# Audio tower: patch embedding, eight-head attention and routed expert MLP

A Trainium2 kernel in raw Bass, and a series of changes to it. Each change is traced through the code, then its result is given.

Body i runs 72 steps: PE issues the scores of item i, the maximum matmuls 48 steps ahead, the weighings, and the tasks of `FILLS`, which prepare item i + 2, turn the row maxima of items i + 1 and i, and finish item i - 1. In the bodies between the first and the last, the fills take turns in one PSUM bank: `bank_free` waits on `s_free` until the fill before has been emptied by the scalar engine (at `EMPTY_AT`) or by the vector engine (PROJ and RANK). Queries and keys are split into three bf16 parts, stored to DRAM and loaded back as rows of `q_rows` and `k_rows`, and two further query rows carry the negated row maximum. Semaphores such as `s_exp`, `s_max`, `s_mrow`, `s_turn` and `s_o` order the engines. After the bodies, `run_slots` runs the expert layers over slots of routed rows.

## The inputs

The reference program's inputs, by name, type and shape:

~~~text
x: float32 [16, 750, 23]
L0_tok_W: float32 [128, 115]
L0_tok_b: float32 [128]
L0_tok_gamma: float32 [128]
L0_tok_beta: float32 [128]
L0_attn_Wq: float32 [128, 128]
L0_attn_bq: float32 [128]
L0_attn_Wk: float32 [128, 128]
L0_attn_bk: float32 [128]
L0_attn_Wv: float32 [128, 128]
L0_attn_bv: float32 [128]
L0_attn_Wo: float32 [128, 128]
L0_attn_bo: float32 [128]
L0_ffn_Wr: float32 [128, 8]
L0_ffn_br: float32 [8]
L0_ffn_W1: float32 [8, 128, 512]
L0_ffn_b1: float32 [8, 512]
L0_ffn_W2: float32 [8, 512, 128]
L0_ffn_b2: float32 [8, 128]
~~~

## The kernel

This version passes the check below. Parts that the changes do not touch are left out, as marked.

~~~python
import concourse.bass as bass
from concourse import mybir
from contextlib import ExitStack
def audio_tower(
    nc: bass.Bass,
    x_t: bass.AP,
    tok_w: bass.AP,
    tok_b: bass.AP,
    gamma: bass.AP,
    beta: bass.AP,
    wq: bass.AP,
    bq: bass.AP,
    wk: bass.AP,
    bk: bass.AP,
    wv: bass.AP,
    bv: bass.AP,
    wo: bass.AP,
    bo: bass.AP,
    wr: bass.AP,
    br: bass.AP,
    w1: bass.AP,
    b1: bass.AP,
# ... lines 23 to 25 left out
):
# ... lines 27 to 29 left out
    ALU = mybir.AluOpType
    ACT = mybir.ActivationFunctionType
    AX = mybir.AxisListType
    FEAT, B, T = x_t.shape
    TAPS, D = tok_w.shape
    CONTEXT = TAPS // FEAT
    L = T - CONTEXT + 1
    HALF = L // 2
    H = 8
    DH = D // H
    NT = -(-L // D)
    LP = NT * D
    LAST = L - (NT - 1) * D
    GH = 4
    QUAD = 32
    E, _, HID = w1.shape
    JH = HID // D
    EPS = 1e-5
    SCALE = DH ** -0.5
    NTOK = B * L
    CAP = (-(-NTOK // D) + 1) * D
    DEAD = E * CAP
    SLOTS = (NTOK + E * (D - 1)) // D
    ROUND = 6
    EARLY = ((B - 1) * L - E * (D - 1)) // D // ROUND * ROUND
    assert SLOTS <= 128
    FAR = 1 << 20
    ROW = 2 * D + 4
    ID, GATE = 2 * D, 2 * D + 1
    Q_PARTS = (0, 0, 1, 1, 0, 2)
    K_PARTS = (0, 1, 0, 1, 2, 0)
    KR = len(Q_PARTS) * DH
    KM = KR + 2
    WIDE_Q = 512
    NARROW_Q = L - WIDE_Q
    WIDE_STEPS = NT * GH
    HALF_STEPS = WIDE_STEPS + NT * GH // 2
    STEPS = 2 * HALF_STEPS
    HALF_GROUPS = 2 * NT
    GROUPS = 2 * HALF_GROUPS
    LEAD = 48
    WEIGH_AT = (8, 11, 15, 19, 24, 27, 31, 32, 34, 36, 38, 39)
    OUT_AT = (28, 41)
    LN1_AT = (13, 14, 16, 19, 20, 21)
    LN2_AT = (30, 32, 33, 34, 36, 37)
    GATE_AT, H_AT = 55, (14, 20)
    T_AT, INV_AT, MULT_AT, BACK_AT, REST_AT = (40, 41, 0, 6), (53, 7), (54, 8), (9, 12), (16, 24)
    ROUTE_AT = (42, 43, 44, 46, 48, 51)
    RANK_AT = (57, 58, 59, 66, 69)
    LOAD1_AT = (20, 22, 24, 26, 29, 30, 35, 36, 38, 39, 41, 42)
    LOAD0_AT = (69, 71, 73, 75, 77, 78, 80, 82, 83, 86, 87, 89)
    SCATTER_AT = (0, 2, 4, 6, 9, 11)
    N_ST, N_MX, N_P = 3, 3, 3
    WIDE = 16
    CHUNKS = ((0, 1), (1, 3), (3, 6), (6, 9), (9, 12), (12, B))
    SPAN = B * T - (CONTEXT - 1)
    q_dram = nc.dram_tensor("q_parts_dram", (D, 3, L), bf16).ap()
    k_dram = nc.dram_tensor("k_parts_dram", (D, 3, L), bf16).ap()
    rows_dram = nc.dram_tensor("routed_rows_dram", (DEAD + D, ROW), fp32).ap()
    out_rows = out.rearrange("b t d -> (b t) d")
    ctx = ExitStack()
    with ctx:
        def sb(name, shape, dt=fp32):
            return ctx.enter_context(nc.sbuf_tensor(name, shape, dt))
        def sem(name):
            return ctx.enter_context(nc.semaphore(name))
        seq = sb("seq", [128, B * LP])
        RING, QW = N_P * GH * WIDE_Q, H * LP // 2
# ... lines 98 to 105 left out
        merged = arena[:, RING + 2 * QW + LP:RING + 2 * QW + 2 * LP]
        k_rows = [sb(f"k_rows{n}", [KM, H, L], bf16) for n in range(2)]
        values = [sb(f"values{n}", [128, NT, H, 32]) for n in range(3)]
        q_full, k_full = sb("q_full", [128, L]), sb("k_full", [128, L])
        q_rest, k_rest = sb("q_rest", [128, L]), sb("k_rest", [128, L])
        q_part, k_part = sb("q_part", [128, 3, L], bf16), sb("k_part", [128, 3, L], bf16)
        h_t = sb("h_t", [128, LP])
        h_cur = sb("h_cur", [128, NT, D])
        xn_t = sb("xn_t", [128, LP])
        o_un = sb("o_un", [128, 2, LP])
        wo_t, bv_all, bo_t = (o_un[:, 0, D * n:D * (n + 1)] for n in range(3))
        merged_t = sb("merged_t", [128, LP])
        rows = sb("rows", [128, NT, ROW])
        half_max = sb("half_max", [128, H // 2 * NT, 4])
        neg_max = sb("neg_max", [128, H * NT])
        max_parts = sb("max_parts", [128, 2, 2, GH, NT], bf16)
        max_rows = [sb(f"max_rows{g}", [QUAD + GH * NT, D], bf16) for g in range(2)]
        stats = sb("stats", [128, NT, 6])
        mv = sb("mv", [128, NT, 2])
        var_eps = sb("var_eps", [128, NT])
        m_diff, m_both, m_ss, m_half, m_mean, m_var = (sb(f"m_{n}", [128, NT]) for n in ("diff", "both", "ss", "half", "mean", "var"))
        n_diff, n_both, n_ss, n_half, n_mean, n_var = (sb(f"n_{n}", [128, NT]) for n in ("diff", "both", "ss", "half", "mean", "var"))
        rstd = sb("rstd", [128, NT])
        stats2 = sb("stats2", [128, NT, 6])
        mv2 = mv
        var_eps2 = sb("var_eps2", [128, NT])
        rstd2 = sb("rstd2", [128, NT])
        by_tok = sb("by_tok", [128, 2, LP])
        tok_w_sb, mean_w, bo_bc = by_tok[0:TAPS, 0, 0:D], by_tok[:, 0, D:2 * D], by_tok[:, 0, 2 * D:3 * D]
        bn_stats = by_tok[:, 1, 0:2 * B * 6].rearrange("p (n k) -> p n k", k=6)
        r_den = sb("r_den", [128, 2, LP // QUAD])
        logits = sb("logits", [128, NT, E])
# ... lines 138 to 172 left out
        W_ALL = B1 + JH
        w_sb = seq[:, 0:E * W_ALL].rearrange("p (e n) -> p e n", e=E)
        W_LAST = -(-E * W_ALL // LP)
# ... lines 176 to 190 left out
        def of_ring(first, n):
            return p_ring[:, first:first + n]
# ... lines 193 to 198 left out
        N_W = len(slot_w)
        FRONT_BANKS, TAIL_BANKS = (0, 1, 2, 3, 4, 5, 6, 7), (7, 0, 1, 2, 3, 4, 5)
        psum = ctx.enter_context(nc.psum_tensor("psum", [128, 8, 512], fp32))
# ... lines 202 to 254 left out
        s_fx = sem("s_fx")
        s_fxt = sem("s_fxt")
        s_f1 = sem("s_f1")
        s_fr = sem("s_fr")
        s_fw = sem("s_fw")
        s_f2 = sem("s_f2")
        s_fb = sem("s_fb")
        s_fy = sem("s_fy")
        s_cw = sem("s_cw")
        s_cp = sem("s_cp")
        s_ca = sem("s_ca")
        s_cv = sem("s_cv")
        s_apart_v = sem("s_apart_v")
        s_apart_p = sem("s_apart_p")
        FIRST_LOOP = 1
        FILLS = (("HTOK", 0, 6), ("HTOK", 1, 10), ("PROJ", 0, 12), ("PROJ", 1, 21), ("MAX1", 0, 27), ("XNT", 0, 35),
                 ("XNT", 1, 36), ("Q", 0, 41), ("Q", 1, 45), ("K", 0, 48), ("K", 1, 52), ("V", 0, 56),
                 ("RANK", 0, 58), ("MAX0", 0, 63), ("V", 1, 69))
        EMPTY_AT = {("HTOK", 0): 7, ("HTOK", 1): 11, ("MAX1", 0): 27, ("XNT", 0): 35, ("XNT", 1): 36,
                    ("Q", 0): (41, 43), ("Q", 1): (45, 46), ("K", 0): (49, 50), ("K", 1): (53, 54), ("V", 0): 56,
                    ("MAX0", 0): 63, ("V", 1): 71}
        STAGE = {"V": 2, "MAX1": 0, "HTOK": 2, "XNT": 2, "PROJ": -1, "Q": 2, "MAX0": 1, "K": 2, "RANK": -1}
        def live(i, ahead):
            return not isinstance(i, int) or 0 <= i + ahead < B
        def fills_before(i):
            def count(n):
                return sum(0 <= n + STAGE[name] < B for name, *_ in FILLS)
            if isinstance(i, int):
                return sum(count(n) for n in range(-2, i))
            return (i - FIRST_LOOP) * len(FILLS) + sum(count(n) for n in range(-2, FIRST_LOOP))
        def fill(i, task, part):
            k = 0
            for name, p, _ in FILLS:
                if (name, p) == (task, part):
                    return fills_before(i) + (k + 1)
                k += live(i, STAGE[name])
        def bank(i, task, part):
            n = fill(i, task, part) - fills_before(i) - 1
            if is_body(i, FIRST_BODY):
                return psum[:, n % len(FRONT_BANKS), :]
            if is_body(i, LAST_BODY):
                return psum[:, TAIL_BANKS[n % len(TAIL_BANKS)], :]
            return misc
        def bank_free(engine, i, task, part):
            ahead = {FIRST_BODY: len(FRONT_BANKS), LAST_BODY: len(TAIL_BANKS)}.get(i, 1)
            wait(engine, s_free, max(fill(i, task, part) - ahead, fills_before(i)))
        def in_turn(engine, i, task, part):
            if is_body(i, FIRST_BODY) or is_body(i, LAST_BODY):
                wait(engine, s_free, fill(i, task, part) - 1)
        def scores(i, s):
            return i * STEPS + (s + 1)
        def maximum_of(i, s):
            return (i, s + LEAD) if s + LEAD < STEPS else (i + 1, s + LEAD - STEPS)
        def run_bodies(engine, body):
            for i in range(-2, FIRST_LOOP):
                body(i, i % 2)
            for i in range(FIRST_LOOP, B + 1):
                body(i, i % 2)
        def run_slots(engine, ahead, turn, behind=None):
            for s in range(2 * ROUND):
                turn(s, s % ROUND, s // ROUND)
                if behind and s % ROUND == ROUND - 1:
                    behind(s // ROUND)
            rounds = (SLOTS - ahead) // ROUND
            with engine.Fori(2, rounds) as v:
                for u in range(ROUND):
                    turn(v * ROUND + u, u, v)
            for s in range(rounds * ROUND, SLOTS):
                turn(s, s % ROUND, s // ROUND)
        ROUTES, RANKS, MERGED = 6, 4, 4
        TABLES, EARLIES = 12, 10
        TURNS = 10
        def ln_done(b):
            return 3 + (b - 1) if b > 0 else 0
        def ln_p_done(b):
            return 3 + (b - 1) * (MERGED + 3) if b > 0 else 0
        def ln2_p_done(r):
            return r * (MERGED + 4)
        def later(s, n, r, k):
            return s + k, (n + k) % ROUND, r + (n + k) // ROUND
        FIRST_BODY, LAST_BODY = -2, B
        def is_body(i, number):
            return isinstance(i, int) and i == number
        def norm_rows(ops, dst, src, mean_var, r_root, counter):
            for t in range(NT):
                last = ops.tensor_scalar(dst(t), src(t), mean_var[:, t, 0:1], r_root[:, t:t + 1],
                                         ALU.subtract, ALU.mult)
            last.then_inc(counter, 1)
        def split(engine, ops, counts, i, name):
            full, rest, part, k = {"Q": (q_full, q_rest, q_part, 0), "K": (k_full, k_rest, k_part, 3)}[name]
            done = (i + 2) * 6 + k
            engine.wait_ge(s_free, fill(i, name, 1))
            ops.tensor_tensor(rest[:, :], full[:, :], part[:, 0, :], ALU.subtract).then_inc(s_split, 1)
            wait_apart(engine, s_split, done + 1, counts)
            ops.tensor_scalar(part[:, 1, :], rest[:, :], 1.0, None, ALU.mult).then_inc(s_split, 1)
            engine.wait_ge(s_split, done + 2)
            ops.tensor_tensor(part[:, 2, :], rest[:, :], part[:, 1, :], ALU.subtract).then_inc(s_split, 1)
        def pad_regions(engine, experts):
            engine.wait_ge(s_tab, 1)
            for e in experts:
                first = engine.value_load(pad_i[0:1, e:e + 1], min_val=0, max_val=DEAD - D)
                engine.dma_start(rows_dram[bass.ds(first, D), :], pad_row[:, :]).then_inc(s_pad, 16)
        def wait(engine, semaphore, value):
            if not isinstance(value, int) or value > 0:
                engine.wait_ge(semaphore, value)
        def wait_apart(engine, semaphore, value, counts):
            engine.wait_ge(semaphore, value)
            engine.sem_inc(counts, 1)
        def kn(kt):
            return LAST if kt == NT - 1 else D
        def step_of(s):
            g, r = s // HALF_STEPS, s % HALF_STEPS
            if r < WIDE_STEPS:
                return g, True, r // GH, r % GH
            return g, False, (r - WIDE_STEPS) // 2, (r - WIDE_STEPS) % 2 * 2
        def last_step_of(G):
            g, n = G // HALF_GROUPS, G % HALF_GROUPS
            return HALF_STEPS * g + (GH * n + GH - 1 if n < NT else WIDE_STEPS + 2 * (n - NT) + 1)
        def weighed_before(i, g, wide, kt):
            first = i * GROUPS + g * HALF_GROUPS
            if not wide:
                return first + NT // 2 + kt // 2 + 1
            return first + kt - 2 if kt >= N_P else first - NT + 2 * kt + 2
        def load_patches(engine, c, low, high):
            t0, t1 = CHUNKS[c][0] * T, min(CHUNKS[c][1] * T, SPAN)
            taps = bass.AP(x_t.tensor, x_t.offset + low * B * T + t0, [[B * T, high - low], [1, CONTEXT], [1, t1 - t0]])
            engine.dma_start(patches[CONTEXT * low:CONTEXT * high, t0:t1], taps)\
                  .then_inc((s_frames if low == 0 else s_rest)[c], 16)
        def load_tok_w(engine, low, high):
            engine.dma_start(tok_w_sb[CONTEXT * low:CONTEXT * high, :],
                             tok_w.rearrange("(k f) d -> f k d", f=FEAT)[low:high, :, :]).then_inc(s_tokw, 16)
        nc.disable_value_cache = True
        block = ctx.enter_context(nc.Block())
        @block.sync
        def _(sp):
# ... lines 390 to 398 left out
            for j in range(GH):
                sp.dma_start(wo_wr[QUAD * j:QUAD * (j + 1), 0:D],
                             wo.rearrange("(g j c) d -> j g c d", g=2, j=GH)[j, :, :, :]).then_inc(s_const, 16)
                sp.dma_start(bv_sb[QUAD * j:QUAD * (j + 1), :],
                             bv.rearrange("(g j c) -> j g c", g=2, j=GH)[j, :, :].unsqueeze(2)).then_inc(s_const, 16)
            sp.wait_ge(s_pool_c, 2)
            sp.dma_start(rows_dram[DEAD:DEAD + D, :], pad_row[:, :]).then_inc(s_pad, 16)
            def load_parts(par, g, name, wanted, i, steps):
                dst, src, parts = {"Q": (q_rows, q_dram, Q_PARTS), "K": (k_rows, k_dram, K_PARTS)}[name]
                for n, part in enumerate(parts):
                    if part in wanted:
                        step = next(steps)
                        if 0 <= i + step // STEPS < B:
                            sp.wait_ge(s_st, scores(i, step))
                        sp.dma_start(dst[par][DH * n:DH * (n + 1), GH * g:GH * (g + 1), 0:L],
                                     src[64 * g:64 * (g + 1), part, :].rearrange("(h j) t -> j h t", j=DH))\
                          .then_inc(s_ld[g], 16)
            def store_q(i, parts):
                for part in parts:
                    if part == 0:
                        sp.wait_ge(s_free, fill(i, "Q", 1))
                    else:
                        sp.wait_ge(s_split, (i + 2) * 6 + part + 1)
                    sp.dma_start(q_dram[:, part, :], q_part[:, part, :]).then_inc(s_q_w, 16)
            def store_k(i, part):
                if part == 0:
                    sp.wait_ge(s_free, fill(i, "K", 1))
                else:
                    sp.wait_ge(s_split, (i + 2) * 6 + part + 4)
                sp.dma_start(k_dram[:, part, :], k_part[:, part, :]).then_inc(s_k_w[part], 16)
            def load_first_heads(i, par):
                sp.wait_ge(s_q_w, (i + 2) * 48 + 48)
                steps = iter(LOAD0_AT)
                load_parts(par, 0, "Q", (0, 1, 2), i, steps)
                for part in range(3):
                    if is_body(i, FIRST_BODY) and part > 0:
                        store_k(i, part)
                for part in range(3):
                    sp.wait_ge(s_k_w[part], (i + 2) * 16 + 16)
                    load_parts(par, 0, "K", (part,), i, steps)
            def body(i, par):
                if live(i, 1):
                    wait(sp, s_st, i * STEPS if live(i, -1) else 0)
                    load_parts(1 - par, 1, "Q", (0, 1, 2), i, iter(LOAD1_AT))
                if live(i, 0):
                    sp.wait_ge(s_free, fill(i, "MAX1", 0))
                    for n in range(2):
                        sp.dma_start(q_rows[par][KR + n:KR + n + 1, GH:H, :],
                                     max_rows[1][QUAD * n:QUAD * n + GH * NT, :]).then_inc(s_mrow, 16)
                if live(i, 1):
                    load_parts(1 - par, 1, "K", (0, 1, 2), i, iter(LOAD1_AT[6:]))
                if isinstance(i, int) and i == W_LAST + 2:
                    sp.wait_ge(s_ln2, W_LAST + 1)
                    sp.dma_start(w_sb[:, :, W1:W1 + HID], w1.rearrange("e p n -> p e n")).then_inc(s_w, 16)
                    for e in range(E):
                        sp.dma_start(w_sb[:, e, W2:W2 + HID].rearrange("p (j n) -> p j n", j=JH),
                                     w2[e].rearrange("(j p) n -> p j n", p=128)).then_inc(s_w, 16)
                    sp.dma_start(w_sb[:, :, B2:B2 + D], b2.partition_broadcast(128)).then_inc(s_w, 16)
                    sp.dma_start(w_sb[:, :, B1:B1 + JH], b1).then_inc(s_w, 16)
                if live(i, 2):
                    wait(sp, s_ld[1], (i + 2) * 192)
                    store_q(i, range(3 if is_body(i, FIRST_BODY) else 1))
                    store_k(i, 0)
                if live(i, 1):
                    sp.wait_ge(s_free, fill(i, "MAX0", 0))
                    for n in range(2):
                        sp.dma_start(q_rows[1 - par][KR + n:KR + n + 1, 0:GH, :],
                                     max_rows[0][QUAD * n:QUAD * n + GH * NT, :]).then_inc(s_mrow, 16)
                if live(i, 2):
                    if not is_body(i, FIRST_BODY):
                        store_q(i, (1, 2))
                        store_k(i, 1)
                        store_k(i, 2)
                    if live(i, 0):
                        sp.wait_ge(s_st, scores(i, HALF_STEPS - 1))
                    load_first_heads(i, par)
            run_bodies(sp, body)
            def load_slot(s, n, r):
                if not isinstance(r, int) or r > 0:
                    sp.wait_ge(s_fy, s - (ROUND - 1))
                first = sp.value_load(slot_r_i[0:1, bass.ds(s, 1)], min_val=0, max_val=DEAD)
                sp.dma_start(slot_rows[n][:, :], rows_dram[bass.ds(first, D), :]).then_inc(s_in[n], 16)
            sp.wait_ge(s_pv, B * GROUPS)
# ... lines 482 to 500 left out
        def _(pool):
# ... lines 502 to 544 left out
            def merge(st, parts, out_var, counter, done):
# ... lines 546 to 557 left out
                pool.wait_ge(counter, done + 4)
            def body(i, par):
                if live(i, -2):
                    scatter(i, i - 2)
                if live(i, 2):
# ... lines 563 to 574 left out
                    if is_body(i, FIRST_BODY):
                        pool.wait_ge(s_cv, 2)
                    pool.wait_ge(s_free, fill(i, "HTOK", 1))
                    nc.gpsimd.tensor_tensor(h_wr[:, b % 4, :, :], h_wr[:, b % 4, :, :],
                                            row_c[:, :].unsqueeze(1).to_broadcast([128, NT, E]), ALU.add)
# ... lines 580 to 621 left out
            def store_slot(s, n, r):
                wait_apart(pool, s_fy, s + 1, s_apart_p)
                pool.indirect_dma_start(
                    out=out_rows,
                    out_offset=bass.IndirectOffsetOnAxis(ap=slot_id[:, n:n + 1], axis=0),
                    in_=slot_y[n][:, :], in_offset=None, bounds_check=NTOK - 1, oob_is_err=False)\
                    .then_inc(s_out[n], 16)
            run_slots(pool, 0, store_slot)
        @block.scalar
        def _(act):
# ... lines 632 to 641 left out
            def normed(b, k):
                last = nc.scalar.activation(h_t[:, HALF * k:HALF * (k + 1)], seq[:, bass.ds(b * LP + HALF * k, HALF)],
                                            ACT.Identity, bias=bn_shift[:, 0:1], scale=bn_scale[:, 0:1])
                if k == 1:
                    last.then_inc(s_ht, 1)
            normed(0, 0)
            normed(0, 1)
            def copy_out(i, name, part, dst):
                act.wait_ge(s_misc, fill(i, name, part))
                in_turn(act, i, name, part)
                if name == "HTOK":
                    nc.scalar.copy(h_wr[:, (i + 2) % 4, 3 * part:3 * (part + 1), :].rearrange("p t e -> p (t e)"),
                                   bank(i, name, part)[:, 3 * D:3 * D + 3 * E])
                nc.scalar.copy(dst, bank(i, name, part)[:, 0:3 * D]).then_inc(s_free, 1)
            def max_out(i, b, g, name):
                act.wait_ge(s_misc, fill(i, name, 0))
                wait(act, s_mrow, (b - 1) * 64 + 32 * (g + 1) if not isinstance(b, int) or b > 0 else 0)
                for n in range(2):
                    last = nc.scalar.copy(max_rows[g][QUAD * n:QUAD * n + GH * NT, :], misc_b[QUAD * n:QUAD * n + GH * NT, 0:D])
                last.then_inc(s_free, 1)
            def q_or_k(i, name, half, k):
                full, part, bias, scale = {"Q": (q_full, q_part, bq4, SCALE), "K": (k_full, k_part, bk_sb, 1.0)}[name]
                dst = (full[:, :] if k == 0 else part[:, 0, :])[:, HALF * half:HALF * (half + 1)]
                if k == 0:
                    act.wait_ge(s_misc, fill(i, name, half))
                    in_turn(act, i, name, half)
                    if name == "Q":
                        wait(act, s_q_w, (i + 2) * 48)
                    else:
                        for n in range(3):
                            wait(act, s_k_w[n], (i + 2) * 16)
                last = nc.scalar.activation(dst, bank(i, name, half)[:, 0:HALF], ACT.Identity, bias=bias[:, 0:1], scale=scale)
                if k == 1:
                    last.then_inc(s_free, 1)
            def values_out(i, k):
                act.wait_ge(s_misc, fill(i, "V", k))
                in_turn(act, i, "V", k)
                nc.scalar.copy(values[(i + 2) % 3][:, 3 * k:3 * (k + 1), :, 0:DH],
                               bank(i, "V", k)[:, 0:3 * D].rearrange("p (t h d) -> p t h d", t=3, h=H)).then_inc(s_free, 1)
            def constants():
                act.wait_ge(s_cp, 2)
                nc.scalar.copy(wo_t, st_bank[0][:, 0:D]).then_inc(s_ca, 1)
                act.wait_ge(s_cp, 3)
                nc.scalar.copy(wo_wr[:, D:D + E], st_bank[2][:, 0:E])
                nc.scalar.copy(bo_t, mx_bank[0][:, 0:D]).then_inc(s_ca, 1)
            def body(i, par):
                if is_body(i, FIRST_BODY + 1):
                    constants()
                for s in range(STEPS):
# ... lines 691 to 702 left out
                    for p, at in ((0, OUT_AT[0]), (1, OUT_AT[1]), (2, HALF_STEPS + OUT_AT[0]), (3, OUT_AT[1] - HALF_STEPS)):
                        b, ahead = (i, 0) if p < 3 else (i - 1, -1)
                        if s == at and live(i, ahead):
# ... lines 706 to 708 left out
                            first, n = ((0, WIDE_Q), (WIDE_Q, NARROW_Q))[p % 2]
                            nc.scalar.copy(o_un[:, p // 2, first:first + n], o_bank[:, 0:n]).then_inc(s_o, 1)
                    if s == EMPTY_AT["MAX1", 0] and live(i, 0):
                        max_out(i, i, 1, "MAX1")
# ... lines 713 to 732 left out
            def relu(s, n):
                act.wait_ge(s_f1, s + 1)
                act.wait_ge(s_fw, s + 1)
                if not isinstance(s, int) or s >= 2:
                    act.wait_ge(s_f2, s - 1)
                for k in range(JH):
                    last = nc.scalar.activation(slot_ht[n % 2][:, D * k:D * (k + 1)],
                                                psum[:, 2 + n % 2, D * k:D * (k + 1)], ACT.Relu,
                                                bias=slot_w[n % N_W][:, B1 + k:B1 + k + 1])
                last.then_inc(s_fr, 1)
            def xt_evac(s, n):
                act.wait_ge(s_fx, s + 1)
                if not isinstance(s, int) or s >= 2:
                    act.wait_ge(s_f1, s - 1)
                nc.scalar.copy(slot_xt[n % 2][:, :], psum[:, n % 2, 0:D]).then_inc(s_fxt, 1)
            def act_turn(s, n, r):
                if not isinstance(s, int) or s + 1 < SLOTS:
                    xt_evac(s + 1, n + 1)
                relu(s, n)
# ... lines 752 to 754 left out
        def _(dve):
# ... lines 756 to 793 left out
            dve.wait_ge(s_pool_c, 2)
            def layer_stats(k, tiles_of, st, counter):
                op = nc.vector.bn_stats(st[:, k, :], tiles_of[:, k, 0:D])
                if k == NT - 1:
                    op.then_inc(counter, 1)
            def layer_moments(st, mean_var, out_var, counter, done):
                wait_apart(dve, counter, done + 1, s_apart_v)
                for t in range(NT):
                    last = nc.vector.bn_aggr(mean_var[:, t, :], st[:, t, :])
                last.then_inc(counter, 1)
                dve.wait_ge(counter, done + 2)
                nc.vector.tensor_scalar(out_var[:, :], mean_var[:, :, 1], EPS, None, ALU.add).then_inc(counter, 1)
            def maxima(b, g, n):
                k = 3 * g
                n_g = GH * NT
                full = neg_max[:, n_g * g:n_g * (g + 1)].rearrange("p (u t a) -> p u a t", u=2, a=2)
                high, low = (max_parts[:, g, part, :, :].rearrange("p (u a) t -> p u a t", a=2) for part in range(2))
                if n == 0:
                    dve.wait_ge(s_red, b * STEPS + HALF_STEPS * (g + 1))
                    nc.vector.tensor_reduce(neg_max[:, n_g * g:n_g * (g + 1)].rearrange("p (n a) -> p n a", a=2),
                                            half_max[:, n_g // 2 * g:n_g // 2 * (g + 1), :].rearrange("p n (c a) -> p n a c", c=2),
                                            AX.X, ALU.max, negate=True).then_inc(s_max, 1)
                elif n == 1:
                    dve.wait_ge(s_max, b * 6 + (k + 1))
                    nc.vector.tensor_copy(high, full).then_inc(s_max, 1)
                else:
                    dve.wait_ge(s_max, b * 6 + (k + 2))
                    nc.vector.tensor_tensor(low, full, high, ALU.subtract).then_inc(s_max, 1)
            def turn(r, g, k):
                first = LP // 2 * k
                dve.wait_ge(s_o, r * 4 + 2 * g + 1 + k)
                nc.vector.transpose(by_tok[:, g, first:first + LP // 2], o_un[:, g, first:first + LP // 2])\
                  .then_inc(s_turn, 1)
            def inverse(r, g):
                dve.wait_ge(s_turn, r * TURNS + 4 * g + 2)
                nc.vector.reciprocal(r_den[:, g, :], by_tok[:, g, :].rearrange("p (n c) -> p n c", c=QUAD)[:, :, DH])\
                  .then_inc(s_turn, 1)
            def normalise(r, g):
                dve.wait_ge(s_turn, r * TURNS + 4 * g + 3)
                nc.vector.tensor_tensor(
                    merged.rearrange("p (n c) -> p n c", c=QUAD)[:, :, DH * g:DH * (g + 1)],
                    by_tok[:, g, :].rearrange("p (n c) -> p n c", c=QUAD)[:, :, 0:DH],
                    r_den[:, g, :].unsqueeze(2).to_broadcast([128, LP // QUAD, DH]), ALU.mult).then_inc(s_turn, 1)
            def turn_back(r, k):
                dve.wait_ge(s_turn, r * TURNS + 8)
                first = LP // 2 * k
                nc.vector.transpose(merged_t[:, first:first + LP // 2], merged[:, first:first + LP // 2]).then_inc(s_turn, 1)
            def constants():
                dve.wait_ge(s_cp, 2)
                nc.vector.tensor_tensor(bo_all[:, :], bo_bc[:, :], st_bank[1][:, 0:D], ALU.add).then_inc(s_cv, 1)
                dve.wait_ge(s_cp, 4)
                nc.vector.tensor_copy(row_c[:, :], mx_bank[1][:, 0:E]).then_inc(s_cv, 1)
            def residual(i, r, k):
                dve.wait_ge(s_misc, fill(i, "PROJ", k))
                in_turn(dve, i, "PROJ", k)
                if k == 0:
# ... lines 850 to 854 left out
                nc.vector.tensor_tensor(
                    rows[:, 3 * k:3 * (k + 1), 0:D], both[:, :, 0:D],
                    seq[:, bass.ds(r * LP + 3 * D * k, 3 * D)].rearrange("p (t d) -> p t d", t=3), ALU.add)\
                    .then_inc(s_free, 1)
            def per(a):
                return a[:, :].unsqueeze(2).to_broadcast([128, NT, E])
# ... lines 861 to 883 left out
            def ranks(i, r, k):
                if k == 0:
                    dve.wait_ge(s_misc, fill(i, "RANK", 0))
                    in_turn(dve, i, "RANK", 0)
                    nc.vector.tensor_tensor(place[:, :, :],
# ... lines 889 to 891 left out
                elif k == 1:
                    dve.wait_ge(s_rk, r * RANKS + 1)
                    nc.vector.tensor_tensor(next_row[:, :], bank(i, "RANK", 0)[:, NT * E:(NT + 1) * E], next_row[:, :],
                                            ALU.add)\
                      .then_inc(s_free, 1)
                elif k == 2:
                    nc.vector.tensor_tensor(place1[:, :, :], place[:, :, :], picked[:, :, :], ALU.mult)\
# ... lines 899 to 905 left out
            def early_table():
# ... lines 907 to 912 left out
                dve.wait_ge(s_early, 3)
                nc.vector.tensor_copy(full[:, :], full_i[:, :]).then_inc(s_early, 1)
                dve.wait_ge(s_early, 4)
                nc.vector.tensor_tensor_scan(full_cum[:, :], full[:, :], zero_e[:, :], 0.0, ALU.add, ALU.add)
# ... lines 917 to 938 left out
            def early_slots():
                dve.wait_ge(s_early_t, 1)
                nc.vector.tensor_scalar(slot_e_i[:, 0:EARLY], tab_bank[0:1, 0:EARLY], float(E - 1), None, ALU.min)
                nc.vector.tensor_scalar(slot_r_i[:, 0:EARLY], tab_bank[0:1, D:D + EARLY], float(DEAD), None, ALU.min)\
                  .then_inc(s_early_tab, 1)
                dve.wait_ge(s_early_tab, 1)
                dve.wait_ge(s_w, 16 * (E + 3))
            def expert_of(s):
                return dve.value_load(slot_e_i[0:1, bass.ds(s, 1)], min_val=0, max_val=E - 1)
            def weights(e, n):
                nc.vector.tensor_copy(slot_w[n % N_W].unsqueeze(1), w_sb[:, bass.ds(e, 1), :]).then_inc(s_fw, 1)
            def body(i, par):
# ... lines 951 to 954 left out
                for s in range(STEPS):
# ... lines 956 to 983 left out
                    if s in LN1_AT and live(i, 2):
                        if s == LN1_AT[0]:
                            dve.wait_ge(s_free, fill(i, "HTOK", 1))
                            wait(dve, s_ln_p, ln_p_done(i + 2))
                        layer_stats(LN1_AT.index(s), h_cur, stats, s_ln)
# ... lines 989 to 995 left out
                    if s in LN2_AT and live(i, -1):
                        if s == LN2_AT[0]:
                            dve.wait_ge(s_free, fill(i, "PROJ", 1))
                            wait(dve, s_ln2_p, ln2_p_done(i - 1))
                        layer_stats(LN2_AT.index(s), rows, stats2, s_ln2)
# ... lines 1001 to 1066 left out
        def _(pe):
# ... lines 1068 to 1083 left out
            pe.wait_ge(s_cw, 1)
            nc.tensor.matmul(psum[:, 0, 0:E], mean_w[:, :], wr_sb[:, :], start=True, stop=True).then_inc(s_cp, 1)
            pe.wait_ge(s_cw, 3)
            def quad(dst, weights, moving, start=True, stop=True):
                for n in range(0, dst.shape[0], QUAD):
                    m = min(QUAD, dst.shape[0] - n)
                    last = nc.tensor.matmul(dst[n:n + m], weights[:, n:n + m], moving, start=start, stop=stop)
                return last
            def transposes(to, part, src):
                for n in range(3):
                    last = nc.tensor.transpose(to[:, D * n:D * (n + 1)], src(3 * part + n), ident[:, :])
                return last
            def task(i, par, name, part):
                bank_free(pe, i, name, part)
                to = bank(i, name, part)
                if name == "V":
                    for n in range(3):
                        t = 3 * part + n
                        last = quad(to[:, D * n:D * (n + 1)], xn_t[:, D * t:D * (t + 1)], wv_sb[:, :])
                elif name in ("MAX0", "MAX1"):
                    g = int(name[3])
                    pe.wait_ge(s_max, (i + (1 - g)) * 6 + 3 * (g + 1))
                    for n in range(2):
                        last = nc.tensor.transpose(misc_b[QUAD * n:QUAD * n + GH * NT, 0:D],
                                                   max_parts[:, g, n, :, :].rearrange("p h t -> p (h t)"), identb[:, :])
                elif name == "HTOK":
                    pe.wait_ge(s_ht, (i + 2) + 1)
                    last = transposes(to, part, lambda t: h_t[:, D * t:D * (t + 1)])
                    for n in range(3):
                        t = 3 * part + n
                        last = quad(to[:, 3 * D + E * n:3 * D + E * (n + 1)], h_t[:, D * t:D * (t + 1)], wr_c[:, :])
                elif name == "XNT":
                    pe.wait_ge(s_ln_p, ln_p_done(i + 3) - 1)
                    last = transposes(to, part, lambda t: xn[:, t, :])
                elif name == "PROJ":
                    pe.wait_ge(s_turn, (i - 1) * TURNS + 9 + part)
                    for n in range(3):
                        t = 3 * part + n
                        last = quad(to[:, (D + E) * n:(D + E) * (n + 1)], merged_t[:, D * t:D * (t + 1)], wo_wr[:, :])
                elif name in ("Q", "K"):
                    if name == "Q" and part == 0:
                        pe.wait_ge(s_free, fill(i, "XNT", 1))
                    for first, n in ((0, HALF // 2), (HALF // 2, HALF - HALF // 2)):
                        last = quad(to[:, first:first + n], (wq_sb if name == "Q" else wk_sb)[:, :],
# ... lines 1128 to 1151 left out
            def constants():
                nc.tensor.transpose(st_bank[0][:, 0:D], wo_wr[:, 0:D], ident[:, :])
                nc.tensor.matmul(st_bank[1][:, 0:D], bv_all, wo_wr[:, 0:D], start=True, stop=True).then_inc(s_cp, 1)
                pe.wait_ge(s_ca, 1)
                pe.wait_ge(s_cv, 1)
                nc.tensor.matmul(st_bank[2][:, 0:E], wo_t, wr_c[:, :], start=True, stop=True)
                nc.tensor.transpose(mx_bank[0][:, 0:D], bo_all[:, :], ident[:, :]).then_inc(s_cp, 1)
                pe.wait_ge(s_ca, 2)
                nc.tensor.matmul(mx_bank[1][:, 0:E], bo_t, wr_c[:, :], start=True, stop=True).then_inc(s_cp, 1)
            def body(i, par):
                if is_body(i, FIRST_BODY + 1):
                    pe.wait_ge(s_free, fills_before(i))
                    constants()
                if is_body(i, LAST_BODY):
                    pe.wait_ge(s_exp, B * STEPS)
                    pe.wait_ge(s_red, B * STEPS)
                for s in range(STEPS):
                    if live(i, 0):
                        g, wide, kt, j = step_of(s)
                        h = GH * g + j
                        if s % HALF_STEPS == 0:
                            pe.wait_ge(s_mrow, i * 64 + 32 * (g + 1))
                        wait(pe, s_exp, scores(i, s) - N_ST)
                        if wide:
                            quad(st_bank[s % N_ST][0:kn(kt), 0:WIDE_Q], k_rows[par][0:KM, h, D * kt:D * kt + kn(kt)],
                                 q_rows[par][0:KM, h, 0:WIDE_Q]).then_inc(s_st, 1)
                        else:
                            for n in range(2):
# ... lines 1180 to 1183 left out
                    if 0 <= b < B:
# ... lines 1185 to 1188 left out
                        if n < 2:
                            quad(mx_bank[m % N_MX][:, 0:WIDE_Q], q_rows[b % 2][0:KR, 2 * u + n, D * t:D * (t + 1)],
                                 k_rows[b % 2][0:KR, 2 * u + n, 0:WIDE_Q]).then_inc(s_mx, 1)
                        else:
                            for a in range(2):
# ... lines 1194 to 1202 left out
                    if is_body(i, LAST_BODY) and s == WEIGH_AT[-1] - HALF_STEPS + 1:
                        pe.wait_ge(s_early, EARLIES)
                        nc.tensor.transpose(tab_bank[0:1, 0:D], early_e[:, :], ident[:, :])
                        nc.tensor.transpose(tab_bank[0:1, D:2 * D], early_r[:, :], ident[:, :]).then_inc(s_early_t, 1)
                    for name, part, at in FILLS:
                        if s == at and live(i, STAGE[name]):
                            task(i, par, name, part)
            run_bodies(pe, body)
            pe.wait_ge(s_free, fill(LAST_BODY, "RANK", 0))
            def late_rows(r):
                if r == 1:
                    pe.wait_ge(s_tab, TABLES - 1)
                    nc.tensor.transpose(tab_bank[0:1, 0:D], slot_e[:, :], ident[:, :])
                    nc.tensor.transpose(tab_bank[0:1, D:2 * D], slot_r[:, :], ident[:, :]).then_inc(s_tab_t, 1)
            def x_t_slot(s, n, r):
                pe.wait_ge(s_in[n], r * 16 + 16)
                if not isinstance(s, int) or s >= 2:
                    pe.wait_ge(s_fxt, s - 1)
                nc.tensor.transpose(psum[:, n % 2, 0:D], slot_rows[n][:, D:2 * D], ident[:, :]).then_inc(s_fx, 1)
            def layer1(s, n):
                pe.wait_ge(s_fw, s + 1)
                pe.wait_ge(s_fxt, s + 1)
                if not isinstance(s, int) or s >= 2:
                    pe.wait_ge(s_fr, s - 1)
                for k in range(JH):
                    last = nc.tensor.matmul(psum[:, 2 + n % 2, D * k:D * (k + 1)],
                                            slot_w[n % N_W][:, W1 + D * k:W1 + D * (k + 1)], slot_xt[n % 2][:, :],
                                            start=True, stop=True)
                last.then_inc(s_f1, 1)
            def layer2(s, n):
                pe.wait_ge(s_fr, s + 1)
                if not isinstance(s, int) or s >= 3:
                    pe.wait_ge(s_fb, s - 2)
                for k in range(JH):
                    last = nc.tensor.matmul(psum[:, 5 + n % 3, 0:D], slot_ht[n % 2][:, D * k:D * (k + 1)],
                                            slot_w[n % N_W][:, W2 + D * k:W2 + D * (k + 1)],
                                            start=k == 0, stop=k == JH - 1)
                last.then_inc(s_f2, 1)
            def pe_turn(s, n, r):
                if not isinstance(s, int) or s + 1 < SLOTS:
                    layer1(s + 1, n + 1)
                if not isinstance(s, int) or s + 2 < SLOTS:
                    x_t_slot(*later(s, n, r, 2))
                layer2(s, n)
# ... lines 1247 to 1250 left out
def kernel(**inputs):
# ... lines 1252 to 1254 left out
    def a(name):
        return np.asarray(inputs[name])
# ... lines 1257 to 1268 left out
    args = [nc.dram_tensor(n, v.shape, mybir.dt.from_np(v.dtype), kind="ExternalInput").ap()
# ... lines 1270 to 1272 left out
    args.append(nc.dram_tensor("out_dram", shape, mybir.dt.float32, kind="ExternalOutput").ap())
# ... lines 1274 to 1276 left out
~~~

## The check

Each version is built for the chip and then run in the instruction-level simulator with its race detector on. The run must end, and the outputs must be finite and agree with the reference within bounds. A version can fail by a data race (a PSUM bank conflict among them), a semaphore race, a deadlock, NaN or inf, wrong values, a read of memory that it has not written, or a refusal by the build. The simulator fills memory that was never written with NaN and refuses most reads of bytes that still belong to an earlier tile.

## Change 1, to the kernel above

~~~diff
--- before.py
+++ after.py
@@ -267,12 +267,12 @@
         s_apart_v = sem("s_apart_v")
         s_apart_p = sem("s_apart_p")
         FIRST_LOOP = 1
-        FILLS = (("HTOK", 0, 6), ("HTOK", 1, 10), ("PROJ", 0, 12), ("PROJ", 1, 21), ("MAX1", 0, 27), ("XNT", 0, 35),
-                 ("XNT", 1, 36), ("Q", 0, 41), ("Q", 1, 45), ("K", 0, 48), ("K", 1, 52), ("V", 0, 56),
-                 ("RANK", 0, 58), ("MAX0", 0, 63), ("V", 1, 69))
-        EMPTY_AT = {("HTOK", 0): 7, ("HTOK", 1): 11, ("MAX1", 0): 27, ("XNT", 0): 35, ("XNT", 1): 36,
-                    ("Q", 0): (41, 43), ("Q", 1): (45, 46), ("K", 0): (49, 50), ("K", 1): (53, 54), ("V", 0): 56,
-                    ("MAX0", 0): 63, ("V", 1): 71}
+        FILLS = (("HTOK", 0, 5), ("HTOK", 1, 9), ("PROJ", 0, 12), ("PROJ", 1, 21), ("MAX1", 0, 29), ("XNT", 0, 35),
+                 ("XNT", 1, 38), ("Q", 0, 40), ("Q", 1, 45), ("K", 0, 48), ("K", 1, 52), ("V", 0, 56),
+                 ("RANK", 0, 58), ("MAX0", 0, 64), ("V", 1, 71))
+        EMPTY_AT = {("HTOK", 0): 5, ("HTOK", 1): 9, ("MAX1", 0): 29, ("XNT", 0): 35, ("XNT", 1): 38,
+                    ("Q", 0): (42, 43), ("Q", 1): (45, 46), ("K", 0): (49, 50), ("K", 1): (53, 54), ("V", 0): 56,
+                    ("MAX0", 0): 65, ("V", 1): 71}
         STAGE = {"V": 2, "MAX1": 0, "HTOK": 2, "XNT": 2, "PROJ": -1, "Q": 2, "MAX0": 1, "K": 2, "RANK": -1}
         def live(i, ahead):
             return not isinstance(i, int) or 0 <= i + ahead < B
~~~

The change moves several FILLS and EMPTY_AT steps, so that HTOK, MAX1, XNT, Q, MAX0 and V are filled or emptied at other steps. Two things are to be checked: whether each fill's waits, through s_free, s_max and s_ln_p, can be met by work that does not itself wait on that fill, and whether the scalar engine's copies still follow the order that fill counts.

With LEAD = 48 and 72 steps, item i's last maximum matmul is issued at body step 23, and step 35 of item i + 1 at body step 59. `maxima` follows from these through `s_red`, so the `s_max` counts 6i + 6 and 6(i + 1) + 3 rest on work ahead of the MAX1 fill at 29 and the MAX0 fill at 64. XNT's `s_ln_p` count comes from statistics at `LN1_AT` 13 to 21, which wait for HTOK part 1, emptied at 9; XNT fills at 35 and 38. `s_free` asks only for the fill before. None of these waits rests on the fill that makes it.

In the order of `FILLS` the emptyings fall at 5, 9, 16, 24, 29, 35, 38, 43, 46, 50, 54, 56, 58, 65 and 71, with 16, 24 and 58 on the vector engine. The list rises, so the copies keep the order that `fill` counts. Each following fill, 9, 12, 21, 29 up to 71 and the next body's 5, is no earlier than its predecessor's emptying.

Verdict: it passes the check.

Result: the version passed the check.

## Change 2, to the kernel above

~~~diff
--- before.py
+++ after.py
@@ -68,14 +68,14 @@
     HALF_GROUPS = 2 * NT
     GROUPS = 2 * HALF_GROUPS
     LEAD = 48
-    WEIGH_AT = (8, 11, 15, 19, 24, 27, 31, 32, 34, 36, 38, 39)
-    OUT_AT = (28, 41)
-    LN1_AT = (13, 14, 16, 19, 20, 21)
-    LN2_AT = (30, 32, 33, 34, 36, 37)
+    WEIGH_AT = (7, 11, 15, 19, 24, 27, 31, 32, 34, 35, 37, 39)
+    OUT_AT = (28, 40)
+    LN1_AT = (13, 15, 16, 18, 20, 21)
+    LN2_AT = (29, 32, 33, 35, 36, 37)
     GATE_AT, H_AT = 55, (14, 20)
-    T_AT, INV_AT, MULT_AT, BACK_AT, REST_AT = (40, 41, 0, 6), (53, 7), (54, 8), (9, 12), (16, 24)
-    ROUTE_AT = (42, 43, 44, 46, 48, 51)
-    RANK_AT = (57, 58, 59, 66, 69)
+    T_AT, INV_AT, MULT_AT, BACK_AT, REST_AT = (38, 41, 1, 5), (54, 6), (63, 8), (9, 12), (17, 24)
+    ROUTE_AT = (42, 43, 44, 45, 46, 48)
+    RANK_AT = (57, 58, 60, 68, 71)
     LOAD1_AT = (20, 22, 24, 26, 29, 30, 35, 36, 38, 39, 41, 42)
     LOAD0_AT = (69, 71, 73, 75, 77, 78, 80, 82, 83, 86, 87, 89)
     SCATTER_AT = (0, 2, 4, 6, 9, 11)
~~~

The change moves entries of the weighing, output, layer-norm, turn, routing and ranking step tables, leaving FILLS and EMPTY_AT as they were. Two things are to be checked: whether s_turn's ten increments per item still arrive in the order that turn, inverse, normalise and turn_back count on, and whether WEIGH_AT and OUT_AT still satisfy weighed_before and the reuse of o_bank without a circular wait.

The vector engine's steps for one item are 38 and 41 (`turn`, half 0), 54 (`inverse`), 63 (`normalise`), then in the next body 1, 5, 6, 8, 9 and 12. They rise, so the ten increments come as counts 1 to 10. `inverse` waits for 2 and 6, `normalise` for 3 and 7, `turn_back` for 8, and PROJ on PE, at 12 and 21, for 9 and 10. The four output copies fall at 28, 40, 64 and 4, each ahead of its `turn` at 38, 41, 1 and 5. Every count is supplied by an earlier step.

`last_step_of` gives 3, 7, 11, 15, 19, 23, 25 up to 35, and each `WEIGH_AT` entry is at least 4 later, while PE has waited for exponentials through step s - 3. `weighed_before` holds steps 12, 16, 20, 24, 28, 32, 36, 40 and 44 for weighings at 7, 11, 15, 19, 24, 27, 32, 35 and 39, all earlier. `o_bank` is copied at 28, between weighings 27 and 31, and at 40, between 39 and 43. No circle closes.

Verdict: it passes the check.

Result: the version passed the check.

## Change 3, on top of change 2

~~~diff
--- before.py
+++ after.py
@@ -118,8 +118,8 @@
         rows = sb("rows", [128, NT, ROW])
         half_max = sb("half_max", [128, H // 2 * NT, 4])
         neg_max = sb("neg_max", [128, H * NT])
-        max_parts = sb("max_parts", [128, 2, 2, GH, NT], bf16)
-        max_rows = [sb(f"max_rows{g}", [QUAD + GH * NT, D], bf16) for g in range(2)]
+        max_parts = sb("max_parts", [128, 2, NT, 2, GH], bf16)
+        max_rows = [sb(f"max_rows{g}", [2 * GH, L], bf16) for g in range(2)]
         stats = sb("stats", [128, NT, 6])
         mv = sb("mv", [128, NT, 2])
         var_eps = sb("var_eps", [128, NT])
@@ -443,8 +443,8 @@
                 if live(i, 0):
                     sp.wait_ge(s_free, fill(i, "MAX1", 0))
                     for n in range(2):
-                        sp.dma_start(q_rows[par][KR + n:KR + n + 1, GH:H, :],
-                                     max_rows[1][QUAD * n:QUAD * n + GH * NT, :]).then_inc(s_mrow, 16)
+                        sp.dma_start(q_rows[par][KR + n:KR + n + 1, GH:H, 0:L],
+                                     max_rows[1][GH * n:GH * (n + 1), :]).then_inc(s_mrow, 16)
                 if live(i, 1):
                     load_parts(1 - par, 1, "K", (0, 1, 2), i, iter(LOAD1_AT[6:]))
                 if isinstance(i, int) and i == W_LAST + 2:
@@ -462,8 +462,8 @@
                 if live(i, 1):
                     sp.wait_ge(s_free, fill(i, "MAX0", 0))
                     for n in range(2):
-                        sp.dma_start(q_rows[1 - par][KR + n:KR + n + 1, 0:GH, :],
-                                     max_rows[0][QUAD * n:QUAD * n + GH * NT, :]).then_inc(s_mrow, 16)
+                        sp.dma_start(q_rows[1 - par][KR + n:KR + n + 1, 0:GH, 0:L],
+                                     max_rows[0][GH * n:GH * (n + 1), :]).then_inc(s_mrow, 16)
                 if live(i, 2):
                     if not is_body(i, FIRST_BODY):
                         store_q(i, (1, 2))
@@ -656,9 +656,7 @@
             def max_out(i, b, g, name):
                 act.wait_ge(s_misc, fill(i, name, 0))
                 wait(act, s_mrow, (b - 1) * 64 + 32 * (g + 1) if not isinstance(b, int) or b > 0 else 0)
-                for n in range(2):
-                    last = nc.scalar.copy(max_rows[g][QUAD * n:QUAD * n + GH * NT, :], misc_b[QUAD * n:QUAD * n + GH * NT, 0:D])
-                last.then_inc(s_free, 1)
+                nc.scalar.copy(max_rows[g][:, :], misc_b[0:2 * GH, 0:L]).then_inc(s_free, 1)
             def q_or_k(i, name, half, k):
                 full, part, bias, scale = {"Q": (q_full, q_part, bq4, SCALE), "K": (k_full, k_part, bk_sb, 1.0)}[name]
                 dst = (full[:, :] if k == 0 else part[:, 0, :])[:, HALF * half:HALF * (half + 1)]
@@ -806,8 +804,8 @@
             def maxima(b, g, n):
                 k = 3 * g
                 n_g = GH * NT
-                full = neg_max[:, n_g * g:n_g * (g + 1)].rearrange("p (u t a) -> p u a t", u=2, a=2)
-                high, low = (max_parts[:, g, part, :, :].rearrange("p (u a) t -> p u a t", a=2) for part in range(2))
+                full = neg_max[:, n_g * g:n_g * (g + 1)].rearrange("p (u t a) -> p t u a", u=2, a=2)
+                high, low = (max_parts[:, g, :, part, :].rearrange("p t (u a) -> p t u a", a=2) for part in range(2))
                 if n == 0:
                     dve.wait_ge(s_red, b * STEPS + HALF_STEPS * (g + 1))
                     nc.vector.tensor_reduce(neg_max[:, n_g * g:n_g * (g + 1)].rearrange("p (n a) -> p n a", a=2),
@@ -1103,9 +1101,9 @@
                 elif name in ("MAX0", "MAX1"):
                     g = int(name[3])
                     pe.wait_ge(s_max, (i + (1 - g)) * 6 + 3 * (g + 1))
-                    for n in range(2):
-                        last = nc.tensor.transpose(misc_b[QUAD * n:QUAD * n + GH * NT, 0:D],
-                                                   max_parts[:, g, n, :, :].rearrange("p h t -> p (h t)"), identb[:, :])
+                    for t in range(NT):
+                        last = nc.tensor.transpose(misc_b[0:2 * GH, D * t:D * (t + 1)],
+                                                   max_parts[:, g, t, :, :].rearrange("p a h -> p (a h)"), identb[:, :])
                 elif name == "HTOK":
                     pe.wait_ge(s_ht, (i + 2) + 1)
                     last = transposes(to, part, lambda t: h_t[:, D * t:D * (t + 1)])
~~~

The change stores max_parts by query tile, transposes each tile into eight partitions of misc_b, and copies and loads max_rows as eight rows of L columns. Two things are to be checked: whether the rearranged full, high and low views agree on head and tile order through to q_rows, and whether no score matmul reads columns past L in the q_rows rows from KR on.

`tensor_reduce` writes half g of `neg_max` as (u, t, a): column 12u + 2t + a, head 2u + a. `full` reads it by t, u, a; `high` and `low` address `max_parts[:, g, :, part, :]` by t and (u a), so element (t, part, h) is head h's maximum in tile t. The rearrange "p a h -> p (a h)" sends part n of head h to partition 4n + h, and tile t to columns 128t onward. The scalar copy starts at partition 0, and only DMAs start at partition 4. Each DMA moves four rows of L into four heads of row KR + n, so head and tile order agree.

`q_rows` is 768 columns wide, since 24 rows of 128 filled four heads before. Columns from L on in rows 96 and 97 now receive nothing from these DMAs. The maximum matmuls read full tiles but only rows `0:KR`, which is 0 to 95. The wide scores read rows `0:KM` at columns 0 to 511, and the rest is `NARROW_Q = L - WIDE_Q` columns, ending at L - 1. None of these ranges reaches the unwritten columns.

Verdict: it passes the check.

Result: the version passed the check.

## Change 4, on top of change 3

~~~diff
--- before.py
+++ after.py
@@ -267,12 +267,12 @@
         s_apart_v = sem("s_apart_v")
         s_apart_p = sem("s_apart_p")
         FIRST_LOOP = 1
-        FILLS = (("HTOK", 0, 6), ("HTOK", 1, 10), ("PROJ", 0, 12), ("PROJ", 1, 21), ("MAX1", 0, 27), ("XNT", 0, 35),
-                 ("XNT", 1, 36), ("Q", 0, 41), ("Q", 1, 45), ("K", 0, 48), ("K", 1, 52), ("V", 0, 56),
-                 ("RANK", 0, 58), ("MAX0", 0, 63), ("V", 1, 69))
-        EMPTY_AT = {("HTOK", 0): 7, ("HTOK", 1): 11, ("MAX1", 0): 27, ("XNT", 0): 35, ("XNT", 1): 36,
-                    ("Q", 0): (41, 43), ("Q", 1): (45, 46), ("K", 0): (49, 50), ("K", 1): (53, 54), ("V", 0): 56,
-                    ("MAX0", 0): 63, ("V", 1): 71}
+        FILLS = (("HTOK", 0, 5), ("HTOK", 1, 9), ("PROJ", 0, 12), ("PROJ", 1, 21), ("MAX1", 0, 29), ("XNT", 0, 35),
+                 ("XNT", 1, 38), ("Q", 0, 40), ("Q", 1, 45), ("K", 0, 48), ("K", 1, 52), ("V", 0, 56),
+                 ("RANK", 0, 58), ("MAX0", 0, 64), ("V", 1, 71))
+        EMPTY_AT = {("HTOK", 0): 5, ("HTOK", 1): 9, ("MAX1", 0): 29, ("XNT", 0): 35, ("XNT", 1): 38,
+                    ("Q", 0): (42, 43), ("Q", 1): (45, 46), ("K", 0): (49, 50), ("K", 1): (53, 54), ("V", 0): 56,
+                    ("MAX0", 0): 65, ("V", 1): 71}
         STAGE = {"V": 2, "MAX1": 0, "HTOK": 2, "XNT": 2, "PROJ": -1, "Q": 2, "MAX0": 1, "K": 2, "RANK": -1}
         def live(i, ahead):
             return not isinstance(i, int) or 0 <= i + ahead < B
~~~

The change moves several FILLS and EMPTY_AT steps while the order of the fills and the other step tables stay the same. Two things are to be checked: whether filling and emptying HTOK, MAX1, XNT and V at the same step lets PE and the scalar engine both advance, and whether the vector engine's residual, ranks and maxima can still meet PE's waits on s_free and s_max.

PE issues the scores of step s, then the fill of step s; the scalar copy waits on `s_misc` for that fill. HTOK (5, 9), MAX1 (29), XNT (35, 38) and V (56, 71) share their steps with their copies. Before such a fill PE has asked for `s_exp` only through step s - 3, and for `s_free` of the fill before, emptied at 71 of the previous body, 5, 24, 29, 35, 54 and 65 in turn. All lie ahead of the shared step, so PE fills without needing the copy that waits for it, and the copy then frees the bank for the next fill.

`residual` empties PROJ at `REST_AT` 17 and 24, ahead of the fills at 21 and 29. `ranks` with k == 1 runs at 58 and adds to `s_free` ahead of MAX0 at 64. `maxima` rests on maximum matmuls that PE issues by step 23 for MAX1 and step 59 for MAX0, so `s_max` reaches 6i + 6 and 6(i + 1) + 3 from work PE has already issued. Both waits are met.

Verdict: it passes the check.

Result: the version passed the check.

## Change 5, on top of change 2

~~~diff
--- before.py
+++ after.py
@@ -267,12 +267,12 @@
         s_apart_v = sem("s_apart_v")
         s_apart_p = sem("s_apart_p")
         FIRST_LOOP = 1
-        FILLS = (("HTOK", 0, 6), ("HTOK", 1, 10), ("PROJ", 0, 12), ("PROJ", 1, 21), ("MAX1", 0, 27), ("XNT", 0, 35),
-                 ("XNT", 1, 36), ("Q", 0, 41), ("Q", 1, 45), ("K", 0, 48), ("K", 1, 52), ("V", 0, 56),
-                 ("RANK", 0, 58), ("MAX0", 0, 63), ("V", 1, 69))
-        EMPTY_AT = {("HTOK", 0): 7, ("HTOK", 1): 11, ("MAX1", 0): 27, ("XNT", 0): 35, ("XNT", 1): 36,
-                    ("Q", 0): (41, 43), ("Q", 1): (45, 46), ("K", 0): (49, 50), ("K", 1): (53, 54), ("V", 0): 56,
-                    ("MAX0", 0): 63, ("V", 1): 71}
+        FILLS = (("HTOK", 0, 5), ("HTOK", 1, 9), ("PROJ", 0, 12), ("PROJ", 1, 21), ("MAX1", 0, 29), ("XNT", 0, 35),
+                 ("XNT", 1, 38), ("Q", 0, 40), ("Q", 1, 45), ("K", 0, 48), ("K", 1, 52), ("V", 0, 56),
+                 ("RANK", 0, 58), ("MAX0", 0, 64), ("V", 1, 71))
+        EMPTY_AT = {("HTOK", 0): 5, ("HTOK", 1): 9, ("MAX1", 0): 29, ("XNT", 0): 35, ("XNT", 1): 38,
+                    ("Q", 0): (42, 43), ("Q", 1): (45, 46), ("K", 0): (49, 50), ("K", 1): (53, 54), ("V", 0): 56,
+                    ("MAX0", 0): 65, ("V", 1): 71}
         STAGE = {"V": 2, "MAX1": 0, "HTOK": 2, "XNT": 2, "PROJ": -1, "Q": 2, "MAX0": 1, "K": 2, "RANK": -1}
         def live(i, ahead):
             return not isinstance(i, int) or 0 <= i + ahead < B
@@ -656,9 +656,7 @@
             def max_out(i, b, g, name):
                 act.wait_ge(s_misc, fill(i, name, 0))
                 wait(act, s_mrow, (b - 1) * 64 + 32 * (g + 1) if not isinstance(b, int) or b > 0 else 0)
-                for n in range(2):
-                    last = nc.scalar.copy(max_rows[g][QUAD * n:QUAD * n + GH * NT, :], misc_b[QUAD * n:QUAD * n + GH * NT, 0:D])
-                last.then_inc(s_free, 1)
+                nc.scalar.copy(max_rows[g][:, :], misc_b[0:QUAD + GH * NT, 0:D]).then_inc(s_free, 1)
             def q_or_k(i, name, half, k):
                 full, part, bias, scale = {"Q": (q_full, q_part, bq4, SCALE), "K": (k_full, k_part, bk_sb, 1.0)}[name]
                 dst = (full[:, :] if k == 0 else part[:, 0, :])[:, HALF * half:HALF * (half + 1)]
~~~

The change moves several FILLS and EMPTY_AT steps and merges the two copies in max_out into one over QUAD + GH * NT partitions. Two things are to be checked: whether the misc_b partitions between GH * NT and QUAD, which the MAX transposes skip, can be read safely and stay unused in max_rows, and whether the new steps leave every wait on s_misc and s_free satisfiable.

`max_out` now reads `misc_b[0:QUAD + GH * NT, 0:D]`, partitions 0 to 55, with GH * NT = 24. The MAX task transposes into partitions 0 to 23 and 32 to 55. The Trainium skill's page "PSUM — Partial Sum Buffer" states that bytes a matmul does not write keep their old data, readable by ScalarE, so partitions 24 to 31 hold the preceding fill. In body -1 that is V part 0, as RANK is not live; its `quad` calls write fp32 on all 128 partitions. Read as bf16, 128 columns of eight partitions contain 512 low halves of fp32 words, pure mantissa bits, and one pattern in 256 has every exponent bit set. That is about two such patterns in this copy, and with two copies an item a copy is all but sure to read NaN.

The DMAs take rows 0 to 23 and 32 to 55 of `max_rows`, so on a chip the eight rows harm nothing; only the check's NaN rule is broken. Emptyings at 5, 9, 17, 24, 29 and on to 71 each precede or equal the next fill, so `s_misc` and `s_free` stay satisfiable. The copy in `max_out` is what fails.

Verdict: it produces NaN or inf.

Result: the version produced NaN or inf.

~~~text
NonfiniteError: psum has 1 nan elements, 0.013950892857142856%
~~~
